# The vector engine's two-instruction recurrence step (state update and clip) and its synchronisation

A Trainium2 kernel in raw Bass, reviewed for correctness before it was run.

## The reference

~~~python
import numpy as np
import jax
import jax.numpy as jnp
def _softmax(x, axis=-1):
    return jax.nn.softmax(x, axis=axis)
def _gelu(x):
    return jax.nn.gelu(x, approximate=True)
def _silu(x):
    return jax.nn.silu(x)
def _sigmoid(x):
    return jax.nn.sigmoid(x)
def _layernorm(x, axis=-1, eps=1e-05):
    m = jnp.mean(x, axis=axis, keepdims=True)
    v = jnp.var(x, axis=axis, keepdims=True)
    return (x - m) / jnp.sqrt(v + eps)
def _scatter_add(tgt, idx, src, axis=0):
    return tgt.at[idx].add(src)
def _segment_sum(src, seg, n):
    return jax.ops.segment_sum(src, seg, n)
kernel_name = 'mk_cond_resid_d1_seqx_r2_e45556'
def setup_inputs(seed: int=0):
    np.random.seed(seed)
    _w = jnp.asarray
    def _rec_inputs():
        import jax
        import jax.numpy as jnp
        _rk = jax.random.key(seed)
        x = -0.0003929 + 0.9999 * jax.random.normal(jax.random.fold_in(_rk, 1), (4, 1024, 512), jnp.float32)
        _lenS = 1024 - jax.random.randint(jax.random.fold_in(_rk, 7), (4,), 0, max(1, 1024 // 4) + 1, jnp.int32)
        _lenS2 = 1024 - jax.random.randint(jax.random.fold_in(_rk, 8), (4,), 0, max(1, 1024 // 4) + 1, jnp.int32)
        cond_2048 = 0.00782532 + 1.00527 * jax.random.normal(jax.random.fold_in(_rk, 11), (4, 1024), jnp.float32)
        return (x, cond_2048)
    x, cond_2048 = _rec_inputs()
    def _L0_cond_setup():
        import jax, jax.numpy as jnp
        import numpy as np
        B, S, D_MODEL, D_INNER, D_STATE = (4, 2048, 512, 1024, 16)
        key = jax.random.key(seed)
        ks = jax.random.split(key, 12)
        inp = {'x': jax.random.normal(ks[0], (B, S, D_MODEL), jnp.float32), 't_emb': jax.random.normal(ks[1], (B, D_INNER), jnp.float32), 'W_in': jax.random.normal(ks[2], (2 * D_INNER, D_MODEL), jnp.float32) * 0.02, 'W_conv': jax.random.normal(ks[3], (D_INNER, 1, 4), jnp.float32) * 0.1, 'b_conv': jnp.zeros((D_INNER,), jnp.float32), 'ln_g': jnp.ones((D_INNER,), jnp.float32), 'ln_b': jnp.zeros((D_INNER,), jnp.float32), 'W_xproj': jax.random.normal(ks[4], (3 * D_STATE, D_INNER), jnp.float32) * 0.02, 'W_dt': jax.random.normal(ks[5], (D_STATE, D_STATE), jnp.float32) * 0.01, 'b_dt': jax.random.uniform(ks[6], (D_STATE,), jnp.float32) * 0.1, 'A_log': jax.random.normal(ks[7], (D_STATE,), jnp.float32) * 0.1, 'D': jnp.ones((D_INNER,), jnp.float32) * 0.1, 'W_out': jax.random.normal(ks[8], (D_MODEL, D_INNER), jnp.float32) * 0.02}
        return inp
    _L0_cond_all = _L0_cond_setup()
    _L0_cond_in = {k: v for k, v in _L0_cond_all.items() if k in ('W_in', 'W_conv', 'b_conv', 'ln_g', 'ln_b', 'W_xproj', 'W_dt', 'b_dt', 'A_log', 'D', 'W_out')}
    del _L0_cond_all
    return {'x': x, 'cond_2048': cond_2048, 'L0_cond_W_in': _L0_cond_in['W_in'], 'L0_cond_W_conv': _L0_cond_in['W_conv'], 'L0_cond_b_conv': _L0_cond_in['b_conv'], 'L0_cond_ln_g': _L0_cond_in['ln_g'], 'L0_cond_ln_b': _L0_cond_in['ln_b'], 'L0_cond_W_xproj': _L0_cond_in['W_xproj'], 'L0_cond_W_dt': _L0_cond_in['W_dt'], 'L0_cond_b_dt': _L0_cond_in['b_dt'], 'L0_cond_A_log': _L0_cond_in['A_log'], 'L0_cond_D': _L0_cond_in['D'], 'L0_cond_W_out': _L0_cond_in['W_out']}
def reference(x, cond_2048, L0_cond_W_in, L0_cond_W_conv, L0_cond_b_conv, L0_cond_ln_g, L0_cond_ln_b, L0_cond_W_xproj, L0_cond_W_dt, L0_cond_b_dt, L0_cond_A_log, L0_cond_D, L0_cond_W_out):
    import jax
    import jax.numpy as jnp
    def _L0_cond_ref(x, t_emb, W_in, W_conv, b_conv, ln_g, ln_b, W_xproj, W_dt, b_dt, A_log, D, W_out):
        import jax, jax.numpy as jnp
        import numpy as np
        B, S, D_MODEL, D_INNER, D_STATE = (4, 2048, 512, 1024, 16)
        d_inner = W_conv.shape[0]
        d_state = A_log.shape[0]
        xr, gate = jnp.split(x @ W_in.T, 2, axis=-1)
        xr = xr + t_emb[:, None, :]
        xc = jax.lax.conv_general_dilated(xr.transpose(0, 2, 1), W_conv, (1,), [(3, 0)], feature_group_count=d_inner, dimension_numbers=('NCH', 'OIH', 'NCH')) + b_conv[None, :, None]
        xc = jax.nn.silu(xc).transpose(0, 2, 1)
        mu = xc.mean(-1, keepdims=True)
        var = xc.var(-1, keepdims=True)
        xn = (xc - mu) / jnp.sqrt(var + 1e-05) * ln_g + ln_b
        Bm, Cm, dt = jnp.split(xn @ W_xproj.T, 3, axis=-1)
        dt = jnp.tanh(dt @ W_dt.T + b_dt) * 0.01
        A = -jnp.tanh(A_log)
        Ad = 1.0 + dt * A
        Bd = Bm * jnp.minimum(jnp.linalg.norm(xn, axis=-1, keepdims=True), 1.0)
        h0 = jnp.zeros((xn.shape[0], d_state, d_inner), xn.dtype)
        def step(h, inputs):
            ad, bd, xt, ct = inputs
            h = jnp.clip(h * ad[:, :, None] + bd[:, :, None] * xt[:, None, :], -10.0, 10.0)
            yt = jnp.einsum('bd,bdh->bh', ct, h)
            return (h, yt)
        _, ys = jax.lax.scan(step, h0, (Ad.transpose(1, 0, 2), Bd.transpose(1, 0, 2), xn.transpose(1, 0, 2), Cm.transpose(1, 0, 2)))
        y = ys.transpose(1, 0, 2) + D * xn
        return y * jax.nn.silu(gate) @ W_out.T
    x = x + _L0_cond_ref(x, cond_2048, L0_cond_W_in, L0_cond_W_conv, L0_cond_b_conv, L0_cond_ln_g, L0_cond_ln_b, L0_cond_W_xproj, L0_cond_W_dt, L0_cond_b_dt, L0_cond_A_log, L0_cond_D, L0_cond_W_out)
    return x
_drawn_inputs = setup_inputs
def setup_inputs(seed=0):
    import zlib
    import numpy as np
    out = dict(_drawn_inputs(seed))
    spreads = {'L0_cond_b_conv': (0.0, 0.1),
     'L0_cond_ln_g': (1.0, 0.2),
     'L0_cond_ln_b': (0.0, 0.1),
     'L0_cond_D': (0.10000000149011612, 0.6)}
    factors = {'L0_cond_W_dt': 8.0, 'L0_cond_b_dt': 8.0, 'L0_cond_A_log': 8.0}
    for name, (base, spread) in spreads.items():
        noise = np.random.default_rng([zlib.crc32(name.encode()), seed]).standard_normal(out[name].shape)
        drawn = base * np.exp(spread * noise) if base else spread * noise
        out[name] = jnp.asarray(drawn.astype(out[name].dtype))
    for name, factor in factors.items():
        out[name] = (out[name] * factor).astype(out[name].dtype)
    return out
~~~

## The kernel before

This version passed the check below.

~~~python
from contextlib import ExitStack
import concourse.bass as bass
from concourse import mybir
F32 = mybir.dt.float32
BF16 = mybir.dt.bfloat16
ALU = mybir.AluOpType
ACT = mybir.ActivationFunctionType
P = 128
B, S, DM, DI, NS = 4, 1024, 512, 1024, 16
TAPS = 4
T = 32
NCH = S // T
TOK = B * T
NT = DI // P
KC = DM // P
HALF = DI // 2
GRP = 16
NG = T // GRP
SLOTS = T // 4
RING = 16
XB = 4
SPLIT = 3
XROWS = 2 * SPLIT
XK = XROWS * 4 * B
FIRST, SECOND, LATE = 5, 8, 2
PRM_DMAS = 2 * B
EPS = 1e-5
LIM = 10.0
HIST = TAPS - 1
DMA = 16
XW = 3
V_AT = (3, 4, 6)
PR_AT = (24, 26, 27, 28, 29, 31)
STATS, XT, XR0, PROJ, TOK0, TOK1, XR1, GATE0, GATE1 = range(9)
V_BCONV, V_G, V_B, V_D, V_TEMB, V_ALL = TAPS, TAPS + 1, TAPS + 2, TAPS + 3, TAPS + 4, TAPS + 4 + B
def job(k, place):
    if isinstance(k, int):
        if k == -2:
            return (XT, XR0, XR1).index(place)
        if k == NCH - 2:
            return 9 * k + 12 + (STATS, PROJ, TOK0, TOK1, GATE0, GATE1).index(place)
    return k * 9 + (12 + place)
def job_bank(k, par, place):
    return job(k, place) % 2 if isinstance(k, int) else (par + place) % 2
def build(nc, x, vec, w_in, w_out, w_bc, w_dtx, w_dt, nvec, sel, ident, perm, mask, out):
    with ExitStack() as ctx:
        def sb(name, shape, dt=F32):
            return ctx.enter_context(nc.sbuf_tensor(name, shape, dt))
        def ps(name):
            return ctx.enter_context(nc.psum_tensor(name, [P, 512], F32))
        def sem(name):
            return ctx.enter_context(nc.semaphore(name))
        w_in_s = sb("w_in_s", [P, KC, 2 * DI])
        w_out_s = sb("w_out_s", [P, NT, DM])
        w_proj = sb("w_proj", [P, NT, 32, 3])
        w_dtx_s = sb("w_dtx_s", [NS, NT, P])
        w_dt_s = sb("w_dt_s", [NS, 32])
        vec_s = sb("vec_s", [P, NT, V_ALL])
        nvec_s = sb("nvec_s", [P, 2])
        neg_a = sb("neg_a", [P, 2])
        sel_s = sb("sel_s", [XK, 4, P], BF16)
        ident_s = sb("ident_s", [P, P])
        perm_s = sb("perm_s", [P, P])
        mask_s = sb("mask_s", [P, 8])
        mean_w = sb("mean_w", [P, 32])
        pick_w = sb("pick_w", [P, P])
        ones_w = sb("ones_w", [P, 32])
        zeros = sb("zeros", [P, T])
        conv_bias = sb("conv_bias", [P, NT, B])
        neg_w = sb("neg_w", [P, NT, TAPS])
        w_sum = sb("w_sum", [P, NT, 2])
        x_in = sb("x_in", [P, DM])
        x_t = sb("x_t", [P, 2, KC, TOK])
        taps = [sb(f"taps{q}", [P, 4, TAPS, B, HIST + T]) for q in range(2)]
        cv = [sb(f"cv{q}", [P, 512]) for q in range(2)]
        cv2 = sb("cv2", [P, 512])
        xn = sb("xn", [P, NT, TOK])
        sq = sb("sq", [P, NT, TOK])
        st = sb("st", [P, 3, TOK])
        st_part = sb("st_part", [P, 2 * TOK])
        rs = sb("rs", [P, 2, TOK])
        d_xn = [sb(f"d_xn{i}", [P, NT, TOK]) for i in range(2)]
        gate = [sb(f"gate{i}", [P, NT, TOK]) for i in range(2)]
        pr = sb("pr", [P, TOK])
        x_tok = [sb(f"x_tok{h}", [P, 512]) for h in range(2)]
        rem = sb("rem", [P, 512])
        parts = [sb(f"parts{h}", [P, SPLIT, 512], BF16) for h in range(2)]
        xs = [sb(f"xs{i}", [XK, T // 4, 512], BF16) for i in range(2)]
        prm = sb("prm", [P, 4, T])
        tmp = sb("tmp", [P, 4, T])
        prod = sb("prod", [P, 2, T])
        inv = sb("inv", [P, T])
        cp = sb("cp", [P, T])
        par = [sb(f"par{i}", [P, 3, T]) for i in range(2)]
        cw = [sb(f"cw{g}", [P, 4 * (4 * 32 + 8)]) for g in range(NG)]
        w = sb("w", [P, 512])
        g = sb("g", [P, RING, 512])
        y_row = [sb(f"y_row{i}", [P, 512]) for i in range(2)]
        y_sum = [sb(f"y_sum{i}", [P, 32, GRP]) for i in range(2)]
        yg = [sb(f"yg{i}", [P, NT * B, T]) for i in range(2)]
        x_res = sb("x_res", [P, DM])
        o_sb = [sb(f"o_sb{i}", [P, DM]) for i in range(2)]
        xb = [ps(f"xb{i}") for i in range(XB)]
        y_ps = ps("y_ps")
        a_ps = [ps(f"a_ps{i}") for i in range(2)]
        b_ps = ps("b_ps")
        first_loaded, second_loaded, late_loaded = sem("first_loaded"), sem("second_loaded"), sem("late_loaded")
        x_loaded, res_loaded, prm_loaded, xs_loaded, stored = (
            sem(n) for n in ("x_loaded", "res_loaded", "prm_loaded", "xs_loaded", "stored"))
        a_full, a_free, b_full = (sem(n) for n in ("a_full", "a_free", "b_full"))
        xt_ready, silu_done, sq_done = (sem(n) for n in ("xt_ready", "silu_done", "sq_done"))
        taps_free, conv_step, conv_done = ([sem(f"{n}{q}") for q in range(2)] for n in ("taps_free", "conv_step", "conv_done"))
        var_step, ln_step, ln_done, xn_ready, sq_n_done, dxn_ready, gate_ready = (
            sem(n) for n in ("var_step", "ln_step", "ln_done", "xn_ready", "sq_n_done", "dxn_ready", "gate_ready"))
        pr_ready, tok_ready, hi_ready, rem_ready, mid_ready, lo_ready = (
            sem(n) for n in ("pr_ready", "tok_ready", "hi_ready", "rem_ready", "mid_ready", "lo_ready"))
        th_ready, a_ready, prod_ready, inv_ready, par_ready, cp_ready, cw_ready = (
            sem(n) for n in ("th_ready", "a_ready", "prod_ready", "inv_ready", "par_ready", "cp_ready", "cw_ready"))
        x_bc, x_used, clipped, y_batch, y_rows, y_turned, y_summed, gated, out_rows, out_ready = (
            sem(n) for n in ("x_bc", "x_used", "clipped", "y_batch", "y_rows", "y_turned", "y_summed", "gated", "out_rows", "out_ready"))
        consts_set, w_dt_made, w_dt_ready, bias_step, bias_ready, cw_zero, a_made = (
            sem(n) for n in ("consts_set", "w_dt_made", "w_dt_ready", "bias_step", "bias_ready", "cw_zero", "a_made"))
        partial_full, partial_ready = sem("partial_full"), sem("partial_ready")
        bn_ready, u_ready, var_ready, std_ready, rstd_ready = (sem(n) for n in ("bn_ready", "u_ready", "var_ready", "std_ready", "rstd_ready"))
        def chan(jh):
            return (jh % 2) * HALF + (jh // 2) * P
        def chunks(eng, one):
            first = 3
            for k in range(-2, first):
                one(k, k % 2)
            turns = (NCH - 3 - first) // 2
            with eng.Fori(0, turns) as i:
                one(i * 2 + first, first % 2)
                one(i * 2 + (first + 1), (first + 1) % 2)
            for k in range(first + 2 * turns, NCH + 1):
                one(k, k % 2)
        def at(k, which):
            return isinstance(k, int) and k == which
        def has(k, lo, hi):
            return lo <= k <= hi if isinstance(k, int) else True
        def conv(eng, two, c, quad):
            eng.wait_ge(a_free, job(c - 2, (XR0, XR1)[quad]) + 1)
            if has(c, 1, NCH):
                eng.wait_ge(silu_done, c * 2 + (quad - 1))
            tp, total, step, n = taps[quad], cv[quad], conv_step[quad], c * 4
            by_tap = "p (a b t) -> p a b t"
            eng.tensor_tensor(total[:, :].rearrange(by_tap, a=4, b=B), tp[:, :, 0, :, 0:T], tp[:, :, 1, :, 1:1 + T], ALU.add).then_inc(step, 1)
            eng.tensor_tensor(two[:, :].rearrange(by_tap, a=4, b=B), tp[:, :, 2, :, 2:2 + T], tp[:, :, 3, :, 3:3 + T], ALU.add).then_inc(step, 1)
            eng.wait_ge(step, n + 2)
            eng.tensor_tensor(total[:, :], total[:, :], two[:, :], ALU.add).then_inc(step, 1)
            eng.tensor_copy(tp[:, :, :, :, 0:HIST].rearrange("p a k b t -> p (a k b) t"),
                            tp[:, :, :, :, T:T + HIST].rearrange("p a k b t -> p (a k b) t")).then_inc(taps_free[quad], 1)
            eng.wait_ge(step, n + 3)
            rows = total[:, :].rearrange("p (a t) -> p a t", t=T)
            eng.tensor_tensor(rows, rows, conv_bias[:, 4 * quad:4 * quad + 4, :].rearrange("p a b -> p (a b)").unsqueeze(2)
                              .to_broadcast([P, 16, T]), ALU.add).then_inc(step, 1)
            eng.wait_ge(step, n + 4)
            eng.sem_inc(conv_done[quad], 1)
        block = ctx.enter_context(nc.Block())
        @block.sync
        def _(sp):
            w_rows = w_in.rearrange("(c p) n -> p c n", p=P)
            quad_cols = [[slice(HALF * h + 2 * P * quad, HALF * h + 2 * P * (quad + 1)) for h in range(2)] for quad in range(2)]
            sp.dma_start(x_in[:, :], x[:, 0:T, :]).then_inc(x_loaded, DMA)
            for dst, src in ((ident_s[:, :], ident), (vec_s[:, :, :], vec), (nvec_s[:, :], nvec)):
                sp.dma_start(dst, src).then_inc(first_loaded, DMA)
            for cols in quad_cols[0]:
                sp.dma_start(w_in_s[:, :, cols], w_rows[:, :, cols]).then_inc(first_loaded, DMA)
            for cols in quad_cols[1]:
                sp.dma_start(w_in_s[:, :, cols], w_rows[:, :, cols]).then_inc(second_loaded, DMA)
            for dst, src in ((w_proj[:, :, :, :], w_bc), (w_dtx_s[:, :, :], w_dtx), (w_dt_s[:, :], w_dt),
                             (sel_s[:, :, :], sel), (perm_s[:, :], perm), (mask_s[:, :], mask)):
                sp.dma_start(dst, src).then_inc(second_loaded, DMA)
            for dst, src in ((w_in_s[:, :, DI:2 * DI], w_rows[:, :, DI:2 * DI]), (w_out_s[:, :, :], w_out)):
                sp.dma_start(dst, src).then_inc(late_loaded, DMA)
            def one(k, kp):
                np_ = (kp + 1) % 2
                def val(v):
                    return v if isinstance(v, int) else sp.snap(v)
                k0, k1, k2, steps = val(k), val(k + 1), val(k + 2), val(k * T)
                lo_h = [val(k * 2 + (3 + h)) for h in range(2)]
                turned = val(job(k, XT) + 1) if has(k, -2, NCH - 3) else None
                at_prev, at_this, at_next = val((k - 1) * T), val(k * T), val((k + 3) * T)
                if has(k, -2, NCH - 4):
                    sp.wait_ge(a_full, turned)
                    sp.dma_start(x_in[:, :], x[:, bass.ds(at_next, T), :]).then_inc(x_loaded, DMA)
                if has(k, -1, NCH - 2):
                    sp.wait_ge(pr_ready, k2)
                    for b in range(B):
                        sp.dma_start(prm[32 * b:32 * b + 32, 0:3, :], pr[0:96, T * b:T * b + T]).then_inc(prm_loaded, DMA)
                        sp.dma_start(prm[32 * b:32 * b + 32, 3, :], pr[96:P, T * b:T * b + T]).then_inc(prm_loaded, DMA)
                    if has(k, 1, NCH):
                        sp.wait_ge(x_bc, steps)
                    for h in range(2):
                        sp.wait_ge(lo_ready, lo_h[h])
                        wide = xs[np_][:, :, :].ap[0][0]
                        for part in range(SPLIT):
                            rows = bass.AP(tensor=xs[np_][:, :, :].tensor, offset=(2 * part + h) * wide,
                                           ap=[[XROWS * wide, 4 * B], [512, T // 4], [1, 512]])
                            sp.dma_start(rows, parts[h][:, part, :]).then_inc(xs_loaded, DMA)
                if has(k, 1, NCH):
                    sp.wait_ge(out_ready, k0)
                    sp.dma_start(out[:, bass.ds(at_prev, T), :], o_sb[np_][:, :]).then_inc(stored, DMA)
                if has(k, 0, NCH - 1):
                    sp.dma_start(x_res[:, :], x[:, bass.ds(at_this, T), :]).then_inc(res_loaded, DMA)
            chunks(sp, one)
            sp.wait_ge(stored, DMA * NCH)
        @block.tensor
        def _(pe):
            def open_job(k, place):
                n = job(k, place)
                if not isinstance(n, int) or n >= 2:
                    pe.wait_ge(a_free, n - 1)
            def in_quad(k, kp, chunk_par, place, quad, col0, s):
                if s == 0:
                    open_job(k, place)
                jh = 4 * quad + s
                for c in range(KC):
                    mm = pe.matmul(a_ps[job_bank(k, kp, place)][:, TOK * s:TOK * s + TOK],
                                   w_in_s[:, c, col0 + chan(jh):col0 + chan(jh) + P],
                                   x_t[:, chunk_par, c, :], start=(c == 0), stop=(c == KC - 1))
                if s == 3:
                    mm.then_inc(a_full, 1)
            def x_transpose(k, kp):
                open_job(k, XT)
                pe.wait_ge(x_loaded, (k + 3) * DMA)
                for c in range(KC):
                    mm = pe.transpose(a_ps[job_bank(k, kp, XT)][:, TOK * c:TOK * c + TOK],
                                      x_in[:, P * c:P * c + P], ident_s[:, :])
                mm.then_inc(a_full, 1)
            def bring_x(k, kp, t):
                q = t // (T // 4)
                if isinstance(k, int) and k == 0 and t < XB:
                    pass
                else:
                    pe.wait_ge(x_used, k * T + (t - XB + 1))
                pe.matmul(xb[t % XB][:, :], sel_s[:, q, :], xs[kp][:, t % (T // 4), :],
                          start=True, stop=True).then_inc(x_bc, 1)
            def contract(k, slot):
                grp, r = slot // 4, slot % 4
                pe.wait_ge(clipped, k * T + 4 * slot + 4)
                if r == 0:
                    if grp == 0:
                        pe.wait_ge(cw_ready, k * 2 + 1)
                    else:
                        pe.wait_ge(cw_ready, k * 2 + 2)
                    if not (isinstance(k, int) and k == 0 and grp == 0):
                        pe.wait_ge(y_rows, k * 2 + grp)
                for c in range(4):
                    t = 4 * slot + c
                    s = 4 * r + c
                    mm = pe.matmul(y_ps[32 * c:32 * c + 32, :], cw[grp][:, 32 * s:32 * s + 32], g[:, t % RING, :],
                                   start=(r == 0), stop=(r == 3), tile_position=(0, 32 * c))
                mm.then_inc(y_batch, 1)
            def y_turn(k, grp):
                pe.wait_ge(y_rows, k * 2 + (grp + 1))
                if grp == 1:
                    pe.wait_ge(y_turned, k * 2 + 1)
                elif not (isinstance(k, int) and k == 0):
                    pe.wait_ge(out_rows, k)
                for j in range(4):
                    mm = pe.transpose(b_ps[:, P * j:P * j + P], y_row[grp][:, P * j:P * j + P], perm_s[:, :])
                mm.then_inc(b_full, 1)
            def out_part(k, kp, quarter):
                if quarter == 0:
                    pe.wait_ge(gated, k * 2 + 2)
                jh = quarter
                mm = pe.matmul(b_ps[:, :], yg[kp][:, B * jh:B * jh + B, :], w_out_s[:, jh, :],
                               start=(jh == 0), stop=(jh == NT - 1))
                if jh == NT - 1:
                    mm.then_inc(b_full, 1)
            def stats_partial(k, kp):
                open_job(k, STATS)
                if at(k, -1):
                    pe.wait_ge(consts_set, 1)
                pe.wait_ge(sq_done, k * 2 + 4)
                for part, src in ((0, xn), (1, sq)):
                    for jh in range(NT):
                        c = jh % 4
                        mm = pe.matmul(a_ps[job_bank(k, kp, STATS)][32 * c:32 * c + 32, TOK * part:TOK * part + TOK],
                                       mean_w[:, :], src[:, jh, :], start=(jh < 4), stop=(jh >= 4), tile_position=(0, 32 * c))
                mm.then_inc(partial_full, 1)
            def stats_total(k, kp):
                pe.wait_ge(partial_ready, k + 2)
                pe.matmul(a_ps[job_bank(k, kp, STATS)][:, 2 * TOK:4 * TOK], pick_w[:, :], st_part[:, :],
                          start=True, stop=True).then_inc(a_full, 1)
            def project(k, kp, part):
                if part == 0:
                    open_job(k, PROJ)
                    pe.wait_ge(sq_n_done, k * 2 + 4)
                    if at(k, -1):
                        pe.wait_ge(w_dt_ready, 1)
                for jh in range(4 * part, 4 * part + 4):
                    for kind in range(4):
                        lhs = w_cols[:, jh, 32 * kind:32 * kind + 32] if kind < 3 else ones_w[:, :]
                        mm = pe.matmul(a_ps[job_bank(k, kp, PROJ)][32 * kind:32 * kind + 32, 0:TOK], lhs,
                                       (xn if kind < 3 else sq)[:, jh, :], start=(jh == 0), stop=(jh == NT - 1),
                                       tile_position=(0, 32 * kind))
                if part == 1:
                    mm.then_inc(a_full, 1)
            w_cols = w_proj[:, :, :, :].rearrange("p a s k -> p a (s k)")
            def to_tokens(k, kp, h):
                place = (TOK0, TOK1)[h]
                open_job(k, place)
                for j in range(4):
                    mm = pe.transpose(a_ps[job_bank(k, kp, place)][:, P * j:P * j + P], xn[:, 2 * j + h, :], ident_s[:, :])
                mm.then_inc(a_full, 1)
            pe.wait_ge(first_loaded, FIRST * DMA)
            def one(k, kp):
                np_ = (kp + 1) % 2
                scan, front1, front2 = has(k, 0, NCH - 1), has(k, -2, NCH - 3), has(k, -1, NCH - 2)
                back = has(k, 1, NCH)
                for slot in range(SLOTS):
                    for s in range(4):
                        t = 4 * slot + s
                        if scan:
                            if t + XB - 1 < T:
                                bring_x(k, kp, t + XB - 1)
                        if t + XB - 1 >= T and has(k, -1, NCH - 2):
                            if t + XB - 1 == T:
                                pe.wait_ge(xs_loaded, (k + 2) * (2 * SPLIT * DMA))
                            bring_x(k + 1, np_, t + XB - 1 - T)
                        if s == 1:
                            if slot == 0 and back:
                                contract(k - 1, SLOTS - 1)
                            if slot > 0 and scan:
                                contract(k, slot - 1)
                        if slot == 0 and s == 0 and front2:
                            stats_partial(k, kp)
                        if slot == 0 and s == 2 and front2:
                            stats_total(k, kp)
                        if slot == 0 and s == 3 and front1:
                            x_transpose(k, kp)
                        if slot == 1 and s == 0 and back:
                            y_turn(k - 1, 1)
                        if slot == 1 and front1:
                            if s == 0:
                                pe.wait_ge(xt_ready, k + 3)
                            in_quad(k, kp, kp, XR0, 0, 0, s)
                        if slot in (2, 5) and back:
                            out_part(k - 1, np_, 4 * (slot == 5) + s)
                        if slot == 3 and s < 2 and front2:
                            project(k, kp, s)
                        if slot == 3 and s >= 2 and front2:
                            to_tokens(k, kp, s - 2)
                        if slot == 4 and s == 0 and at(k, -2):
                            pe.wait_ge(second_loaded, SECOND * DMA)
                        if slot == 5 and s == 0 and at(k, -2):
                            for jh in range(NT):
                                mm = pe.matmul(b_ps[:, 32 * jh:32 * jh + 32], w_dtx_s[:, jh, :], w_dt_s[:, :], start=True, stop=True)
                            mm.then_inc(w_dt_made, 1)
                        if slot == 6 and s == 0 and at(k, -1):
                            pe.wait_ge(late_loaded, LATE * DMA)
                        if slot == 4 and front1:
                            in_quad(k, kp, kp, XR1, 1, 0, s)
                        if slot == 6 and front2:
                            in_quad(k, kp, np_, GATE0, 0, DI, s)
                        if slot == 6 and s == 3 and scan:
                            y_turn(k, 0)
                        if slot == 7 and front2:
                            in_quad(k, kp, np_, GATE1, 1, DI, s)
            chunks(pe, one)
        @block.scalar
        def _(act):
            def take(k, kp, place):
                act.wait_ge(a_full, job(k, place) + 1)
                return a_ps[job_bank(k, kp, place)]
            def start():
                act.wait_ge(first_loaded, FIRST * DMA)
                act.activation(neg_a[:, 0:1], nvec_s[:, 0:1], ACT.Tanh).then_inc(a_made, 1)
                act.wait_ge(a_made, 1)
                act.activation(neg_a[:, 1:2], neg_a[:, 0:1], ACT.Copy, scale=-0.01).then_inc(a_made, 1)
                act.wait_ge(a_made, 2)
            def gates(k, kp, place, quad, chunk_par):
                src = take(k, kp, place)
                if has(k, 1, NCH):
                    act.wait_ge(gated, k * 2)
                act.activation(gate[chunk_par][:, 4 * quad:4 * quad + 4, :].rearrange("p a b -> p (a b)"), src[:, :],
                               ACT.Silu).then_inc(a_free, 1)
            def rows_out(k, grp):
                act.wait_ge(y_batch, k * SLOTS + 4 * (grp + 1))
                if has(k, 1, NCH):
                    act.wait_ge(b_full, k * 3 - (2 if grp == 0 else 1))
                act.activation(y_row[grp][:, :], y_ps[:, :], ACT.Copy).then_inc(y_rows, 1)
            def turned_out(k, grp):
                act.wait_ge(b_full, k * 3 + (grp + 1))
                if has(k, 1, NCH):
                    act.wait_ge(gated, k * 2 + (grp - 1))
                act.activation(y_sum[grp][:, :, :].rearrange("p a t -> p (a t)"), b_ps[:, :], ACT.Copy).then_inc(y_turned, 1)
            def product_out(k, kp):
                act.wait_ge(b_full, k * 3 + 3)
                if has(k, 1, NCH):
                    act.wait_ge(stored, k * DMA)
                act.activation(o_sb[kp][:, :], b_ps[:, :], ACT.Copy).then_inc(out_rows, 1)
            def silu(c, quad):
                act.wait_ge(conv_done[quad], c + 1)
                part = xn[:, 4 * quad:4 * quad + 4, :].rearrange("p a b -> p (a b)")
                act.activation(part, cv[quad][:, :], ACT.Silu).then_inc(silu_done, 1)
                act.wait_ge(silu_done, c * 2 + (quad + 1))
                act.activation(sq[:, 4 * quad:4 * quad + 4, :].rearrange("p a b -> p (a b)"), part,
                               ACT.Square).then_inc(sq_done, 1)
            def tap_products(k, kp, quad):
                src = take(k, kp, (XR0, XR1)[quad])
                act.wait_ge(taps_free[quad], k + 3)
                for d in range(4):
                    for tap in range(TAPS):
                        last = act.activation(taps[quad][:, d, tap, :, HIST:HIST + T],
                                              src[:, TOK * d:TOK * d + TOK].rearrange("p (b t) -> p b t", b=B),
                                              ACT.Copy, scale=vec_s[:, 4 * quad + d, tap:tap + 1])
                last.then_inc(a_free, 1)
            def one(k, kp):
                np_ = (kp + 1) % 2
                scan, front1, front2 = has(k, 0, NCH - 1), has(k, -2, NCH - 3), has(k, -1, NCH - 2)
                back = has(k, 1, NCH)
                if at(k, -1):
                    start()
                if front2:
                    act.wait_ge(partial_full, k + 2)
                    bank = a_ps[job_bank(k, kp, STATS)]
                    act.activation(st_part[:, :], bank[:, 0:2 * TOK], ACT.Copy).then_inc(partial_ready, 1)
                if back:
                    rows_out(k - 1, 1)
                if front2:
                    src = take(k, kp, STATS)
                    act.activation(st[:, 0, :], src[:, 2 * TOK:3 * TOK], ACT.Copy)
                    act.activation(st[:, 1, :], src[:, 2 * TOK:3 * TOK], ACT.Square)
                    act.activation(st[:, 2, :], src[:, 3 * TOK:4 * TOK], ACT.Copy, bias=EPS).then_inc(a_free, 1)
                if front1:
                    src = take(k, kp, XT)
                    act.activation(x_t[:, kp, :, :].rearrange("p a b -> p (a b)"), src[:, :], ACT.Copy).then_inc(xt_ready, 1)
                    act.wait_ge(xt_ready, k + 3)
                    act.sem_inc(a_free, 1)
                if front2:
                    act.wait_ge(var_ready, k + 2)
                    act.activation(rs[:, 1, :], rs[:, 0, :], ACT.Sqrt).then_inc(std_ready, 1)
                if back:
                    turned_out(k - 1, 1)
                if front2:
                    for quad in range(2):
                        act.wait_ge(ln_done, k * 2 + (3 + quad))
                        for jh in range(4 * quad, 4 * quad + 4):
                            last = act.activation(xn[:, jh, :], xn[:, jh, :], ACT.Identity, bias=vec_s[:, jh, V_B:V_B + 1],
                                                  scale=vec_s[:, jh, V_G:V_G + 1])
                        last.then_inc(xn_ready, 1)
                        act.wait_ge(xn_ready, k * 2 + (3 + quad))
                        act.activation(sq[:, 4 * quad:4 * quad + 4, :].rearrange("p a b -> p (a b)"),
                                       xn[:, 4 * quad:4 * quad + 4, :].rearrange("p a b -> p (a b)"),
                                       ACT.Square).then_inc(sq_n_done, 1)
                if front1:
                    tap_products(k, kp, 0)
                if front2:
                    src = take(k, kp, PROJ)
                    if has(k, 0, NCH):
                        act.wait_ge(prm_loaded, (k + 1) * (PRM_DMAS * DMA))
                    act.activation(pr[:, :], src[:, 0:TOK], ACT.Copy).then_inc(pr_ready, 1)
                    act.wait_ge(pr_ready, k + 2)
                    act.sem_inc(a_free, 1)
                    for h in range(2):
                        src = take(k, kp, (TOK0, TOK1)[h])
                        if has(k, 0, NCH):
                            act.wait_ge(lo_ready, k * 2 + (h + 1))
                            act.wait_ge(xs_loaded, (k + 1) * (2 * SPLIT * DMA))
                        act.activation(x_tok[h][:, :], src[:, :], ACT.Copy).then_inc(tok_ready, 1)
                        act.activation(parts[h][:, 0, :], src[:, :], ACT.Copy).then_inc(hi_ready, 1)
                        act.wait_ge(hi_ready, k * 2 + (3 + h))
                        act.wait_ge(tok_ready, k * 2 + (3 + h))
                        act.sem_inc(a_free, 1)
                    if has(k, 1, NCH):
                        act.wait_ge(y_summed, k * 2)
                    for jh in range(NT):
                        last = act.activation(d_xn[np_][:, jh, :], xn[:, jh, :], ACT.Copy, scale=vec_s[:, jh, V_D:V_D + 1])
                    last.then_inc(dxn_ready, 1)
                if scan:
                    rows_out(k, 0)
                if front2:
                    for h in range(2):
                        act.wait_ge(rem_ready, k * 2 + (3 + h))
                        act.activation(parts[h][:, 1, :], x_tok[h][:, :], ACT.Copy).then_inc(mid_ready, 1)
                    act.wait_ge(prm_loaded, (k + 2) * (PRM_DMAS * DMA))
                    act.activation(tmp[:, 2, :], prm[:, 2, :], ACT.Tanh, bias=nvec_s[:, 1:2]).then_inc(th_ready, 1)
                    act.wait_ge(th_ready, k + 2)
                    act.activation(tmp[:, 3, :], tmp[:, 2, :], ACT.Copy, scale=neg_a[:, 1:2], bias=1.0).then_inc(a_ready, 1)
                    act.activation(tmp[:, 1, :], prm[:, 3, :], ACT.Sqrt).then_inc(bn_ready, 1)
                if front1:
                    tap_products(k, kp, 1)
                if back:
                    product_out(k - 1, np_)
                if front1:
                    silu(k + 2, 0)
                if scan:
                    turned_out(k, 0)
                if front1:
                    silu(k + 2, 1)
                if front2:
                    gates(k, kp, GATE0, 0, np_)
                    gates(k, kp, GATE1, 1, np_)
            chunks(act, one)
        @block.vector
        def _(dve):
            dve.memset(pick_w[:, :], 0.0).then_inc(bias_step, 1)
            dve.wait_ge(bias_step, 1)
            for c in range(4):
                dve.memset(pick_w[32 * c:32 * c + 1, :], 1.0)
            dve.memset(mean_w[:, :], 1.0 / DI)
            dve.memset(zeros[:, :], 0.0)
            dve.memset(g[:, RING - 1, :], 0.0)
            dve.memset(ones_w[:, :], 1.0).then_inc(consts_set, 1)
            dve.wait_ge(first_loaded, FIRST * DMA)
            w_v = vec_s[:, :, 0:TAPS]
            dve.tensor_scalar(neg_w[:, :, :], w_v, -1.0, None, ALU.mult).then_inc(bias_step, 1)
            dve.tensor_tensor(w_sum[:, :, :], w_v[:, :, 0:2], w_v[:, :, 2:4], ALU.add).then_inc(bias_step, 1)
            dve.wait_ge(bias_step, 3)
            for quad in range(2):
                for d in range(4):
                    jh = 4 * quad + d
                    for b in range(B):
                        last = dve.tensor_scalar(taps[quad][:, d, :, b, 0:HIST],
                                                 neg_w[:, jh, :].unsqueeze(2).to_broadcast([P, TAPS, HIST]),
                                                 vec_s[:, jh, V_TEMB + b:V_TEMB + b + 1], None, ALU.mult)
                last.then_inc(taps_free[quad], 1)
            dve.tensor_tensor(w_sum[:, :, 0:1], w_sum[:, :, 0:1], w_sum[:, :, 1:2], ALU.add).then_inc(bias_step, 1)
            dve.wait_ge(bias_step, 4)
            temb = vec_s[:, :, V_TEMB:V_TEMB + B]
            dve.tensor_tensor(conv_bias[:, :, :], temb, w_sum[:, :, 0:1].to_broadcast([P, NT, B]), ALU.mult).then_inc(bias_step, 1)
            dve.wait_ge(bias_step, 5)
            dve.tensor_tensor(conv_bias[:, :, :], conv_bias[:, :, :], vec_s[:, :, V_BCONV:V_BCONV + 1].to_broadcast([P, NT, B]),
                              ALU.add).then_inc(bias_ready, 1)
            def variance(k, piece):
                if piece == 0:
                    dve.wait_ge(a_free, job(k, STATS) + 1)
                    dve.tensor_tensor(rs[:, 0, :], st[:, 2, :], st[:, 1, :], ALU.subtract).then_inc(var_step, 1)
                elif piece == 1:
                    dve.wait_ge(var_step, k + 2)
                    dve.tensor_scalar(rs[:, 0, :], rs[:, 0, :], EPS, None, ALU.max).then_inc(var_ready, 1)
                else:
                    dve.wait_ge(std_ready, k + 2)
                    dve.reciprocal(rs[:, 1, :], rs[:, 1, :]).then_inc(rstd_ready, 1)
            def run_prod(k, kp, piece):
                if piece == 0:
                    dve.wait_ge(a_ready, k + 1)
                    first = isinstance(k, int) and k == 0
                    dve.tensor_tensor_scan(prod[:, kp, :], tmp[:, 3, :], zeros[:, :],
                                           1.0 if first else prod[:, (kp + 1) % 2, T - 1:T], ALU.mult, ALU.add).then_inc(prod_ready, 1)
                elif piece == 1:
                    dve.wait_ge(prod_ready, k + 1)
                    dve.reciprocal(inv[:, :], prod[:, kp, :]).then_inc(inv_ready, 1)
                elif piece == 2:
                    dve.wait_ge(bn_ready, k + 1)
                    dve.scalar_tensor_tensor(out=tmp[:, 0, :], in0=tmp[:, 1, :], scalar=1.0, in1=prm[:, 0, :],
                                             op0=ALU.min, op1=ALU.mult).then_inc(u_ready, 1)
                elif piece == 3:
                    dve.wait_ge(inv_ready, k + 1)
                    dve.tensor_scalar(par[kp][:, 1, :], inv[:, :], LIM, None, ALU.mult)
                elif piece == 4:
                    dve.tensor_scalar(par[kp][:, 2, :], inv[:, :], -LIM, None, ALU.mult)
                else:
                    dve.wait_ge(u_ready, k + 1)
                    dve.tensor_tensor(par[kp][:, 0, :], tmp[:, 0, :], inv[:, :], ALU.mult).then_inc(par_ready, 1)
            def one(k, kp):
                np_ = (kp + 1) % 2
                if not has(k, 0, NCH - 1):
                    if at(k, -2):
                        dve.wait_ge(second_loaded, SECOND * DMA)
                        dve.wait_ge(w_dt_made, 1)
                        dve.tensor_copy(w_proj[:, :, :, 2], b_ps[:, 0:32 * NT].rearrange("p (a b) -> p a b", b=32)).then_inc(w_dt_ready, 1)
                        dve.wait_ge(bias_ready, 1)
                        conv(dve, w, 0, 1)
                    if at(k, -1):
                        for piece in range(3):
                            variance(k, piece)
                        conv(dve, w, 1, 0)
                        for piece in range(6):
                            run_prod(0, 0, piece)
                    return
                first = isinstance(k, int) and k == 0
                for t in range(T):
                    if t % XW == 0:
                        dve.wait_ge(x_bc, k * T + min(t + XW, T))
                    if first and t == 0:
                        dve.wait_ge(par_ready, k + 1)
                    if not (first and t == 0):
                        dve.wait_ge(clipped, k * T + t)
                    dve.scalar_tensor_tensor(out=w[:, :], in0=xb[t % XB][:, :], scalar=par[kp][:, 0, t:t + 1],
                                             in1=g[:, (t - 1) % RING, :], op0=ALU.mult, op1=ALU.add).then_inc(x_used, 1)
                    if has(k, 0, NCH - 2):
                        if t in V_AT:
                            variance(k, V_AT.index(t))
                        if t in PR_AT:
                            run_prod(k + 1, np_, PR_AT.index(t))
                    dve.wait_ge(x_used, k * T + (t + 1))
                    dve.tensor_scalar(g[:, t % RING, :], w[:, :], par[kp][:, 1, t:t + 1], par[kp][:, 2, t:t + 1],
                                      ALU.min, ALU.max).then_inc(clipped, 1)
            chunks(dve, one)
        @block.gpsimd
        def _(pool):
            for i in range(NG):
                last = pool.memset(cw[i][:, :], 0.0)
            last.then_inc(cw_zero, 1)
            pool.wait_ge(cw_zero, 1)
            pool.wait_ge(bias_ready, 1)
            pool.wait_ge(second_loaded, SECOND * DMA)
            def turn_gate(k, kp, grp):
                pool.wait_ge(y_turned, k * 2 + (grp + 1))
                sl = slice(GRP * grp, GRP * grp + GRP)
                if grp == 0:
                    pool.wait_ge(dxn_ready, k + 1)
                pool.tensor_tensor(y_sum[grp][:, :, :], y_sum[grp][:, :, :],
                                   d_xn[kp][:, :, :].rearrange("p a (b t) -> p (a b) t", t=T)[:, :, sl], ALU.add).then_inc(y_summed, 1)
                pool.wait_ge(y_summed, k * 2 + (grp + 1))
                pool.wait_ge(a_free, job(k - 1, GATE1) + 1)
                if has(k, 2, NCH):
                    pool.wait_ge(b_full, k * 3 - 3)
                pool.tensor_tensor(yg[kp][:, :, sl], y_sum[grp][:, :, :],
                                   gate[kp][:, :, :].rearrange("p a (b t) -> p (a b) t", t=T)[:, :, sl],
                                   ALU.mult).then_inc(gated, 1)
            def add_x(k, kp):
                pool.wait_ge(out_rows, k + 1)
                pool.wait_ge(res_loaded, (k + 1) * DMA)
                pool.tensor_tensor(o_sb[kp][:, :], o_sb[kp][:, :], x_res[:, :], ALU.add).then_inc(out_ready, 1)
            def c_weights(k, grp):
                if grp == 0:
                    pool.wait_ge(cp_ready, k + 1)
                if has(k, 1, NCH):
                    pool.wait_ge(y_batch, k * SLOTS - (4 if grp == 0 else 0))
                dst = cw[grp][:, :].rearrange("p (r v) -> p r v", r=4)[:, :, 0:4 * 32]
                dst = dst.rearrange("p r (c m) -> p r c m", c=4)[:, :, :, 0:8]
                src = cp[:, GRP * grp:GRP * grp + GRP].rearrange("p (r c) -> p r c", c=4).unsqueeze(3).to_broadcast([P, 4, 4, 8])
                m = mask_s[:, :].unsqueeze(1).unsqueeze(1).to_broadcast([P, 4, 4, 8])
                pool.tensor_tensor(dst, src, m, ALU.mult).then_inc(cw_ready, 1)
            def center(k):
                pool.wait_ge(a_free, job(k, STATS) + 1)
                for quad in range(2):
                    part = xn[:, 4 * quad:4 * quad + 4, :]
                    pool.tensor_tensor(part, part, st[:, 0:1, :].to_broadcast([P, 4, TOK]), ALU.subtract).then_inc(ln_step, 1)
            def scale(k):
                pool.wait_ge(rstd_ready, k + 2)
                for quad in range(2):
                    part = xn[:, 4 * quad:4 * quad + 4, :]
                    pool.wait_ge(ln_step, k * 2 + (3 + quad))
                    pool.tensor_tensor(part, part, rs[:, 1:2, :].to_broadcast([P, 4, TOK]), ALU.mult).then_inc(ln_done, 1)
            def splits(k):
                for h in range(2):
                    pool.wait_ge(hi_ready, k * 2 + (3 + h))
                    pool.wait_ge(tok_ready, k * 2 + (3 + h))
                    pool.tensor_tensor(x_tok[h][:, :], x_tok[h][:, :], parts[h][:, 0, :], ALU.subtract).then_inc(rem_ready, 1)
                for h in range(2):
                    pool.wait_ge(mid_ready, k * 2 + (3 + h))
                    pool.tensor_tensor(parts[h][:, 2, :], x_tok[h][:, :], parts[h][:, 1, :], ALU.subtract).then_inc(lo_ready, 1)
            def params_b(k, np_):
                pool.wait_ge(prod_ready, k + 2)
                if has(k, 0, NCH):
                    pool.wait_ge(cw_ready, k * 2 + 2)
                pool.tensor_tensor(cp[:, :], prm[:, 1, :], prod[:, np_, :], ALU.mult).then_inc(cp_ready, 1)
            def one(k, kp):
                np_ = (kp + 1) % 2
                scan, front1, front2 = has(k, 0, NCH - 1), has(k, -2, NCH - 3), has(k, -1, NCH - 2)
                if front2:
                    center(k)
                if has(k, 1, NCH):
                    turn_gate(k - 1, np_, 1)
                if scan:
                    c_weights(k, 1)
                if front2:
                    scale(k)
                if has(k, 0, NCH - 3):
                    conv(pool, cv2, k + 2, 0)
                if at(k, -2):
                    conv(pool, cv2, 0, 0)
                if front2:
                    splits(k)
                    params_b(k, np_)
                    c_weights(k + 1, 0)
                if has(k, -1, NCH - 3):
                    conv(pool, cv2, k + 2, 1)
                if has(k, 1, NCH):
                    add_x(k - 1, np_)
                if scan:
                    turn_gate(k, kp, 0)
            chunks(pool, one)
def kernel(x, cond_2048, L0_cond_W_in, L0_cond_W_conv, L0_cond_b_conv, L0_cond_ln_g, L0_cond_ln_b, L0_cond_W_xproj,
           L0_cond_W_dt, L0_cond_b_dt, L0_cond_A_log, L0_cond_D, L0_cond_W_out):
    import ml_dtypes
    import numpy as np
    import concourse.bacc as bacc
    from concourse.bass_utils import run_bass_kernel_spmd
    def tiles(a):
        a = np.asarray(a)
        return np.ascontiguousarray(a.reshape(2, 4, P, -1).transpose(2, 1, 0, 3)).reshape(P, NT, -1)
    w_x = np.asarray(L0_cond_W_xproj)
    bc = tiles(w_x[0:2 * NS].T).reshape(P, NT, 2, NS).transpose(0, 1, 3, 2)
    bc = np.concatenate([bc, np.zeros((P, NT, NS, 1), np.float32)], axis=3)
    dtx = w_x[2 * NS:3 * NS].reshape(NS, 2, 4, P).transpose(0, 2, 1, 3).reshape(NS, NT, P)
    w_dt_t = np.asarray(L0_cond_W_dt).T
    vec = np.concatenate([tiles(L0_cond_W_conv), tiles(L0_cond_b_conv), tiles(L0_cond_ln_g), tiles(L0_cond_ln_b),
                          tiles(L0_cond_D), tiles(np.asarray(cond_2048).T)], axis=2)
    nvec = np.stack([np.tile(np.asarray(L0_cond_A_log), 8), np.tile(np.asarray(L0_cond_b_dt), 8)], axis=1)
    p = np.arange(P)
    batch, half = p // 32, p // 16 % 2
    row = np.arange(XK)
    row_batch, row_q, row_half = row // (4 * XROWS), row // XROWS % 4, row % 2
    sel = ((row_batch[:, None, None] == batch) & (row_half[:, None, None] == half)
           & (row_q[:, None, None] == np.arange(4)[:, None])).astype(ml_dtypes.bfloat16)
    mask = (np.arange(8)[None, :] == (half * 4 + batch)[:, None]).astype(np.float32)
    step_r, step_c, yh, yb = p // 8 % 4, p // 32, p // 4 % 2, p % 4
    perm = (np.arange(P)[None, :] == (yh * 64 + yb * 16 + 4 * step_r + step_c)[:, None]).astype(np.float32)
    arrays = {
        "x_d": np.asarray(x), "vec_d": vec, "w_in_d": np.asarray(L0_cond_W_in).T, "w_out_d": tiles(np.asarray(L0_cond_W_out).T),
        "w_bc_d": np.concatenate([bc, bc], axis=2), "w_dtx_d": dtx,
        "w_dt_d": np.concatenate([w_dt_t, w_dt_t], axis=1), "nvec_d": nvec, "sel_d": sel, "ident_d": np.eye(P, dtype=np.float32),
        "perm_d": perm, "mask_d": mask,
    }
    arrays = {n: np.ascontiguousarray(a) for n, a in arrays.items()}
    nc = bacc.Bacc("TRN2", target_bir_lowering=False, num_devices=1)
    aps = [nc.dram_tensor(n, a.shape, mybir.dt.from_np(a.dtype), kind="ExternalInput").ap() for n, a in arrays.items()]
    out = nc.dram_tensor("out_d", (B, S, DM), F32, kind="ExternalOutput").ap()
    build(nc, *aps, out)
    r = run_bass_kernel_spmd(nc, [arrays], core_ids=[0])
    return r.results[0]["out_d"]
~~~

## The change

The scan runs on the vector engine as two instructions per time step. A `scalar_tensor_tensor` forms `w` from the broadcast input in PSUM and the previous state in ring `g`, and a `tensor_scalar` clips `w` into the next ring slot. The change shortens this serial chain, the longest in the kernel, by letting the clip follow the update directly in the engine's own queue. `x_used` still releases PSUM banks to the tensor engine and `clipped` still paces the next step.

~~~diff
--- before.py
+++ after.py
@@ -586,9 +586,8 @@
                         if t in V_AT:
                             variance(k, V_AT.index(t))
                         if t in PR_AT:
                             run_prod(k + 1, np_, PR_AT.index(t))
-                    dve.wait_ge(x_used, k * T + (t + 1))
                     dve.tensor_scalar(g[:, t % RING, :], w[:, :], par[kp][:, 1, t:t + 1], par[kp][:, 2, t:t + 1],
                                       ALU.min, ALU.max).then_inc(clipped, 1)
             chunks(dve, one)
         @block.gpsimd
~~~

## The check

The check is the build for the chip, then a run in the instruction-level simulator with its race detector on. The run must end, and the outputs must be finite and agree with the reference within bounds. The ways it can end:

A. it passes
B. a data race: two accesses to the same memory (SBUF, PSUM or DRAM) that nothing orders, a PSUM bank conflict among them
C. a semaphore race: a wait that different increments can meet, or an increment or clear that is not ordered with a wait and can change what the wait sees
D. deadlock or hang: instructions wait on each other for ever, whether the build finds the cycle, the simulator stops, or the run times out
E. NaN or inf turns up in an output or on the way
F. wrong values: finite, but they differ from the reference by more than the check allows
G. a read of memory that was never written or still holds another tile's data, or an access out of bounds
H. the build refuses the kernel: no space, an operand or instruction that the hardware rules do not allow, or a check of the builder such as low-precision accumulation
I. the chip stops the program with an error

## The review, before the run

The diff removes one line, `dve.wait_ge(x_used, k * T + (t + 1))`, from the body of the `for t in range(T)` loop. Nothing else moves, so the review covers what that wait ordered.

**Buffer `w` (highest risk).** The writer is `dve.scalar_tensor_tensor(out=w[:, :], ...).then_inc(x_used, 1)`. The reader is `dve.tensor_scalar(g[:, t % RING, :], w[:, :], ...)`. Both run on the vector engine and touch all 128 x 512 fp32 elements of `w`. The removed wait was the only one on the update's completion between them.

At k=0, t=0 the vector stream is now: wait `x_bc` >= 3, wait `par_ready` >= 1, update writes `w`, clip reads `w`. Both waits precede the write, so nothing orders the pair except the queue.

Some trips put other work in between, so each was checked:
- At t = 3, 4 and 6, `variance` waits on `a_free`, `var_step` and `std_ready`. None of these is raised by this update or by anything after it.
- At t = 24, 26, 27, 28, 29 and 31, `run_prod` waits on `a_ready`, `prod_ready`, `bn_ready`, `inv_ready` and `u_ready`, and piece 4 has no wait. These come from the scalar engine or from vector instructions of earlier trips, such as `u_ready` from t=27.
- The other 23 trips of each chunk have nothing in between.

So all 32 x 32 = 1024 steps have an unordered read after write.

**Does queue order suffice?** The Trainium skill's VectorE page says the pipeline flush between vector instructions does not make a same-engine read after write safe. It describes stale reads measured with no semaphore between the two instructions. The same page's "held" condition does not help either, because all operands start in quadrant 0.

A full-width elementwise reader might trail the writer far enough on silicon. The check, however, includes a race detector over accesses.

The rest of the kernel's vector, scalar and GpSimd code follows the same rule:
- `conv` waits on `step` before each dependent add.
- The second `memset` of `pick_w` waits on `bias_step`.
- `neg_a` waits on `a_made`.
- `turn_gate` waits on `y_summed`.

No dependent same-engine pair without a wait was found elsewhere on the vector, scalar or GpSimd engine in the passing version.

**Reuse of `w`.** The next update waits on `clipped >= k*T + t`, so the earlier clip has finished reading. Safe.

**Ring `g`.** Slot t-1 is read after the `clipped` wait. For the tensor engine, `contract` waits on `clipped` at `k*T + 4*slot + 4`. The line is unchanged and the counts match. Safe.

**PSUM `xb`.** `bring_x` waits on `x_used` at `k*T + t - XB + 1`. The update still increments once per step, 32 per chunk. Safe.

**`par`.** Pieces 3 to 5 finish before the t=31 clip of the previous chunk, whose `clipped` increment the next t=0 awaits. Chunk 0 uses `par_ready`. The clip's scalars are therefore ordered. Safe.

**`inv`, `tmp`, `prod`, `rs`.** Their own semaphores and the `clipped` waits still order them. Safe.

**Semaphore counts and deadlock.** Removing a wait cannot create a cycle. No increment was removed, so every remaining threshold is still reached, and no increment became ambiguous.

**Build, shapes and initialisation.** Instructions, access patterns and dtypes are unchanged. `w` is written before it is read in program order.

**Values.** If the simulator executed each queue strictly in order, the numbers would be unchanged. A stale `w` would give wrong but probably finite values, since the clip bounds them.

The place that deserves the least trust is the adjacent pair on `w`, first met at k=0, t=0.

Chances: A 6%, B 89%, C 1%, D 0.5%, E 0.5%, F 2%, G 0.5%, H 0.3%, I 0.2%.

Forecast: B

## The result

The version failed with a data race.

~~~text
RaceCondition: Single-core race (core 0)
READ(w) without proper synchronization with prior op WRITE(w) which is DVE instruction #67, but this READ is only synchronized with DVE instructions through #66.
Prior Instruction I-3987 : DVE TensorScalarPtr wait:S[par_ready]>=1 out=[dt.float32@w_set:[[512, 128], [1, 512]]] in=[dt.float32@xb0_set:[[512, 128], [1, 512]], dt.float32@par0_set:[[96, 128], [1, 1]], dt.float32@g_set+7680:[[8192, 128], [1, 512]]] op0=AluOpType.mult reverse0=False op1=AluOpType.add reverse1=False apply_transpose=False is_tensor_scalar_addr=False is_scalar_tensor_tensor=True is_tensor_tensor_scan=False negate_second_output=False  update:S[x_used]++1
Current Instruction I-3988 : DVE TensorScalarPtr out=[dt.float32@g_set:[[8192, 128], [1, 512]]] in=[dt.float32@w_set:[[512, 128], [1, 512]], dt.float32@par0_set+32:[[96, 128], [1, 1]], dt.float32@par0_set+64:[[96, 128], [1, 1]]] op0=AluOpType.min reverse0=False op1=AluOpType.max reverse1=False apply_transpose=False is_tensor_scalar_addr=False is_scalar_tensor_tensor=False is_tensor_tensor_scan=False negate_second_output=False  update:S[clipped]++1
~~~

## The repair

A later version passed the same check. Against the failing version:

~~~diff
--- before.py
+++ after.py
@@ -22,7 +22,7 @@
 SPLIT = 3
 XROWS = 2 * SPLIT
 XK = XROWS * 4 * B
-FIRST, SECOND, LATE = 5, 8, 2
+FIRST, SECOND, LATE = 4, 8, 2
 PRM_DMAS = 2 * B
 EPS = 1e-5
 LIM = 10.0
@@ -104,7 +104,7 @@
         y_ps = ps("y_ps")
         a_ps = [ps(f"a_ps{i}") for i in range(2)]
         b_ps = ps("b_ps")
-        first_loaded, second_loaded, late_loaded = sem("first_loaded"), sem("second_loaded"), sem("late_loaded")
+        ident_loaded, first_loaded, second_loaded, late_loaded = sem("ident_loaded"), sem("first_loaded"), sem("second_loaded"), sem("late_loaded")
         x_loaded, res_loaded, prm_loaded, xs_loaded, stored = (
             sem(n) for n in ("x_loaded", "res_loaded", "prm_loaded", "xs_loaded", "stored"))
         a_full, a_free, b_full = (sem(n) for n in ("a_full", "a_free", "b_full"))
@@ -162,7 +162,8 @@
             w_rows = w_in.rearrange("(c p) n -> p c n", p=P)
             quad_cols = [[slice(HALF * h + 2 * P * quad, HALF * h + 2 * P * (quad + 1)) for h in range(2)] for quad in range(2)]
             sp.dma_start(x_in[:, :], x[:, 0:T, :]).then_inc(x_loaded, DMA)
-            for dst, src in ((ident_s[:, :], ident), (vec_s[:, :, :], vec), (nvec_s[:, :], nvec)):
+            sp.dma_start(ident_s[:, :], ident).then_inc(ident_loaded, DMA)
+            for dst, src in ((vec_s[:, :, :], vec), (nvec_s[:, :], nvec)):
                 sp.dma_start(dst, src).then_inc(first_loaded, DMA)
             for cols in quad_cols[0]:
                 sp.dma_start(w_in_s[:, :, cols], w_rows[:, :, cols]).then_inc(first_loaded, DMA)
@@ -223,6 +224,8 @@
                     mm.then_inc(a_full, 1)
             def x_transpose(k, kp):
                 open_job(k, XT)
+                if at(k, -2):
+                    pe.wait_ge(ident_loaded, DMA)
                 pe.wait_ge(x_loaded, (k + 3) * DMA)
                 for c in range(KC):
                     mm = pe.transpose(a_ps[job_bank(k, kp, XT)][:, TOK * c:TOK * c + TOK],
@@ -305,7 +308,6 @@
                 for j in range(4):
                     mm = pe.transpose(a_ps[job_bank(k, kp, place)][:, P * j:P * j + P], xn[:, 2 * j + h, :], ident_s[:, :])
                 mm.then_inc(a_full, 1)
-            pe.wait_ge(first_loaded, FIRST * DMA)
             def one(k, kp):
                 np_ = (kp + 1) % 2
                 scan, front1, front2 = has(k, 0, NCH - 1), has(k, -2, NCH - 3), has(k, -1, NCH - 2)
@@ -316,7 +318,11 @@
                         if scan:
                             if t + XB - 1 < T:
                                 bring_x(k, kp, t + XB - 1)
-                        if t + XB - 1 >= T and has(k, -1, NCH - 2):
+                        if at(k, -1) and t == 6 * 4:
+                            pe.wait_ge(xs_loaded, 2 * SPLIT * DMA)
+                            for first in range(XB - 1):
+                                bring_x(0, 0, first)
+                        if t + XB - 1 >= T and has(k, 0, NCH - 2):
                             if t + XB - 1 == T:
                                 pe.wait_ge(xs_loaded, (k + 2) * (2 * SPLIT * DMA))
                             bring_x(k + 1, np_, t + XB - 1 - T)
@@ -336,6 +342,8 @@
                         if slot == 1 and front1:
                             if s == 0:
                                 pe.wait_ge(xt_ready, k + 3)
+                                if at(k, -2):
+                                    pe.wait_ge(first_loaded, FIRST * DMA)
                             in_quad(k, kp, kp, XR0, 0, 0, s)
                         if slot in (2, 5) and back:
                             out_part(k - 1, np_, 4 * (slot == 5) + s)
@@ -399,6 +407,12 @@
                 act.wait_ge(silu_done, c * 2 + (quad + 1))
                 act.activation(sq[:, 4 * quad:4 * quad + 4, :].rearrange("p a b -> p (a b)"), part,
                                ACT.Square).then_inc(sq_done, 1)
+            def times_d(k, np_):
+                if has(k, 1, NCH):
+                    act.wait_ge(y_summed, k * 2)
+                for jh in range(NT):
+                    last = act.activation(d_xn[np_][:, jh, :], xn[:, jh, :], ACT.Copy, scale=vec_s[:, jh, V_D:V_D + 1])
+                last.then_inc(dxn_ready, 1)
             def tap_products(k, kp, quad):
                 src = take(k, kp, (XR0, XR1)[quad])
                 act.wait_ge(taps_free[quad], k + 3)
@@ -465,11 +479,8 @@
                         act.wait_ge(hi_ready, k * 2 + (3 + h))
                         act.wait_ge(tok_ready, k * 2 + (3 + h))
                         act.sem_inc(a_free, 1)
-                    if has(k, 1, NCH):
-                        act.wait_ge(y_summed, k * 2)
-                    for jh in range(NT):
-                        last = act.activation(d_xn[np_][:, jh, :], xn[:, jh, :], ACT.Copy, scale=vec_s[:, jh, V_D:V_D + 1])
-                    last.then_inc(dxn_ready, 1)
+                    if not at(k, -1):
+                        times_d(k, np_)
                 if scan:
                     rows_out(k, 0)
                 if front2:
@@ -483,6 +494,9 @@
                     act.activation(tmp[:, 1, :], prm[:, 3, :], ACT.Sqrt).then_inc(bn_ready, 1)
                 if front1:
                     tap_products(k, kp, 1)
+                if at(k, -1):
+                    times_d(k, np_)
+                    act.wait_ge(dxn_ready, 1)
                 if back:
                     product_out(k - 1, np_)
                 if front1:
@@ -587,6 +601,7 @@
                             variance(k, V_AT.index(t))
                         if t in PR_AT:
                             run_prod(k + 1, np_, PR_AT.index(t))
+                    dve.wait_ge(x_used, k * T + (t + 1))
                     dve.tensor_scalar(g[:, t % RING, :], w[:, :], par[kp][:, 1, t:t + 1], par[kp][:, 2, t:t + 1],
                                       ALU.min, ALU.max).then_inc(clipped, 1)
             chunks(dve, one)
~~~

## Which parts matter

Each of these was run through the same check:

- the repair without its part at lines 226 to 308 (from `pe.wait_ge(x_loaded, (k + 3) * DMA)`) of the failing version: passed the check
- only the part of the repair at lines 25 to 25 (from `FIRST, SECOND, LATE = 5, 8, 2`) of the failing version: failed with a semaphore race ("SemaphoreRace: DVE (I-3903) waits for semaphore $100 first_loaded >= 64, which can be met by SP (I-53) (incremented it to 16), SP (I-54) (incremented it to 32), SP (I-55) (incremented it to 48), SP (I-56) (incremented it to 64) and also by SP (I-54) (incremented it to 32), SP (I-55) (incremented it to 48), SP (I-56) (incremented it to 64), SP (I-57) (incremented it to 80): on hardware the wait may pass after either.")
- only the part of the repair at lines 107 to 165 (from `first_loaded, second_loaded, late_loaded = sem("first_loaded"), sem("s`) of the failing version: deadlocked ("DeadlockException: Deadlock detected! / simulate(): machine quiescent with 18 timeline(s) still parked — deadlock: /   core 0 I-2709: parked on SemWait { wait: SyncWait { sync_type: semaphore, id: 109, ant_name: Some("a_full"), wait_mode: sem_ge_imm, wait_value: Some(1), wait_reg: None }, receive_overhead_ns: 8 }")
- the repair without its part at lines 25 to 25 (from `FIRST, SECOND, LATE = 5, 8, 2`) of the failing version: deadlocked ("DeadlockException: Deadlock detected! / simulate(): machine quiescent with 52 timeline(s) still parked — deadlock: /   core 0 I-2714: parked on SemWait { wait: SyncWait { sync_type: semaphore, id: 109, ant_name: Some("a_full"), wait_mode: sem_ge_imm, wait_value: Some(2), wait_reg: None }, receive_overhead_ns: 4 }")
- the repair without its part at lines 319 to 339 (from `if t + XB - 1 >= T and has(k, -1, NCH - 2):`) of the failing version: failed with a data race ("RaceCondition: Single-core race (core 0) / READ(w_in_s) without proper synchronization with prior op WRITE(w_in_s) that updates first_loaded to 48, but this READ only waited on first_loaded >= 0. The prior op is SDMA packets on HWDGE queue of SP (qSPDynamicHW) engines 0,1,2,3,4,5,6,7,8,9,10,11,12,13,14,15 (#4 on engine 0). / Prior Instruction I-56 :  SP DMACopy out=[dt.float32@w_in_s_set:[[8192, 128], [2048, 4], [1, 256]]] in=[dt.float32@w_in_d_set:[[2048, 128], [262144, 4], [1, 256]]] queue=qSPDynamicHW mode=Copy oob_is_err=True cce_op=AluOpType.bypass ")
- only the part of the repair at lines 319 to 339 (from `if t + XB - 1 >= T and has(k, -1, NCH - 2):`) of the failing version: failed with a data race, as before

## Why

**The fault.** Each step of the scan is a dependent pair on the vector engine. The update `dve.scalar_tensor_tensor(out=w[:, :], ...).then_inc(x_used, 1)` writes all of `w`. The clip `dve.tensor_scalar(g[:, t % RING, :], w[:, :], ...)` reads all of `w`. The change deleted the only wait on the update's completion between them: `dve.wait_ge(x_used, k * T + (t + 1))`.

**Which trip the tool stopped at.** The prior instruction carries `wait:S[par_ready]>=1`, which the code emits only under `if first and t == 0:` with k = 0. It reads `g_set+7680`, and 7680 / 512 = 15, which is slot (0 - 1) % 16. The clip reads `par0_set+32` and `par0_set+64`, columns 1 and 2 of `par[0]` at t = 0, and writes slot 0 of `g`. So it is the first step of the scan.

**The numbers 66 and 67.** Vector instructions, waits and `sem_inc` left out, count as follows:
- 9 memsets, then `neg_w` and `w_sum`: 11.
- 32 writes of the `taps` heads: 43.
- One `w_sum` add and two `conv_bias` writes: 46.
- Chunk -2, one copy and the five of `conv`: 52.
- Chunk -1, three of `variance`, five of `conv` and six of `run_prod`: 66.

Instruction 66 is therefore the `run_prod` piece that raises `par_ready`, and 67 is the update. The wait on `par_ready` proves work through 66. Nothing after it proves 67, which is what the message says.

**What removes it.** The last hunk of the repair restores `dve.wait_ge(x_used, k * T + (t + 1))`. Only the update raises `x_used`, once per step, so the threshold (1 at this trip) is met exactly when this trip's update has finished. This orders the read after the write, so it is a cure and does not merely quiet the detector. The evidence is direct: the failing version differs from the passing one before it by this line alone, so restoring it gives a version already run and passed.

**What has nothing to do with it.** The rest of the repair reworks start-up and moves work.
- The part at lines 319 to 339 alone failed with a data race as before. Left out, it takes away the new wait on `first_loaded` ahead of the first `in_quad`, and the run raced on `w_in_s` instead.
- Line 25 and the part at lines 107 to 165 belong together. `FIRST = 4` with five loads still on `first_loaded` is the semaphore race at 64.
- `FIRST = 5` with four loads makes waits for 80 while only 64 can arrive. With only lines 107 to 165, the tensor engine waits for 80 before its first transpose, and a waiter for `a_full` 1 parks. With all but line 25, it transposes first, then waits for 80 before `in_quad`, and a waiter for `a_full` 2 parks.
- The repair passed without lines 226 to 308, so the check does not need that part to pass.

**Not settled.** No run shows the moved `times_d` lines alone, but they read `xn` and `vec_s`, write `d_xn` and use `y_summed` and `dxn_ready`; they do not touch `w`. The tool stopped at the first step, so the same race on later trips follows from the code, not from a run.

## On a chip

It may do harm: the Trainium skill's VectorE page reports measured cases in which a vector instruction directly behind another, with no semaphore between them, read stale data, among them a copy of a tile's tail that saw the last columns the previous instruction wrote as stale. Its measured cases are not a full-width fp32 clip after an update, so whether this pair would read stale columns of `w`, and which ones, is not shown.

## The review in hindsight

The review was right. The deciding step was to list what the vector stream still waits on at k=0, t=0, "wait `x_bc` >= 3, wait `par_ready` >= 1", and to see that "both waits precede the write, so nothing orders the pair except the queue". It then declined to take queue order as proof and named the first trip, which the tool's operands confirm.

There are two small flaws. It names the update as the writer of `w`, but `w` is also passed to `conv` as `two` in chunks -2 and -1. That use is harmless, because `conv` waits for `step` at n + 3, raised by the add that reads `two`, before going on. It also says 23 trips "of each chunk" have nothing in between. In the last chunk `has(k, 0, NCH - 2)` is false, so all 32 have nothing in between.

## What to carry to other kernels

When a wait is removed between two instructions of one engine, look for the buffer that the first writes and the second reads, and ask which remaining wait proves that the first has completed. On the vector engine queue order is not such a proof, either for the race detector or, by the measurements on the VectorE page, on the chip. A semaphore kept for another engine, as `x_used` is for the tensor engine, can also be what orders a pair on its own engine. When a load is moved to another semaphore, change every threshold on the old one that counted it in the same edit, and check that the load's readers are still ordered after the load: the partial runs that split the move from the threshold raced or hung.
